# A change to a kernel

A Trainium2 kernel in raw Bass. Each change is traced through the code before it is run; then its result is given, and at the end why.

## The inputs

From the reference program:

~~~python
kernel_name = 'mk_prb_d1_jaxref_r4_b561d4'
_drawn_inputs = setup_inputs
def setup_inputs(seed: int=0):
    np.random.seed(seed)
    _w = jnp.asarray
    def _L0_attn_setup():
        import jax, jax.numpy as jnp
        import numpy as np
        D_MODEL = 512
        NUM_HEADS = 16
        DK = D_MODEL // NUM_HEADS
        key = jax.random.key(seed)
        kx, kq, kk, kv, ko = jax.random.split(key, 5)
        s = 1.0 / np.sqrt(D_MODEL)
        return {'x': jax.random.normal(kx, (4, 512, D_MODEL), dtype=jnp.float32), 'Wq': jax.random.normal(kq, (D_MODEL, D_MODEL), dtype=jnp.float32) * s, 'Wk': jax.random.normal(kk, (D_MODEL, D_MODEL), dtype=jnp.float32) * s, 'Wv': jax.random.normal(kv, (D_MODEL, D_MODEL), dtype=jnp.float32) * s, 'Wo': jax.random.normal(ko, (D_MODEL, D_MODEL), dtype=jnp.float32) * s}
    _L0_attn_in = _L0_attn_setup()
    def _L0_ffn_setup():
        import jax, jax.numpy as jnp
        import numpy as np
        B, S, H, I = (1, 64, 512, 1536)
        def _quantized_matmul(x, w, scale):
            wq = w.astype(jnp.float8_e4m3fn).astype(x.dtype)
            y = jnp.einsum('bsi,io->bso', x, wq)
            return y * scale
        key = jax.random.key(seed)
        ks = jax.random.split(key, 7)
        return {'x': jax.random.normal(ks[0], (B, S, H), dtype=jnp.float32), 'gate_w': jax.random.normal(ks[1], (H, I), dtype=jnp.float32) * 0.02, 'up_w': jax.random.normal(ks[2], (H, I), dtype=jnp.float32) * 0.02, 'down_w': jax.random.normal(ks[3], (I, H), dtype=jnp.float32) * 0.02, 'gate_scale': jax.random.uniform(ks[4], (I,), dtype=jnp.float32, minval=0.5, maxval=1.5), 'up_scale': jax.random.uniform(ks[5], (I,), dtype=jnp.float32, minval=0.5, maxval=1.5), 'down_scale': jax.random.uniform(ks[6], (H,), dtype=jnp.float32, minval=0.5, maxval=1.5)}
    _L0_ffn_in = _L0_ffn_setup()
    _d = {'L0_attn_x': _L0_attn_in['x'], 'L0_attn_Wq': _L0_attn_in['Wq'], 'L0_attn_Wk': _L0_attn_in['Wk'], 'L0_attn_Wv': _L0_attn_in['Wv'], 'L0_attn_Wo': _L0_attn_in['Wo'], 'L0_ffn_gate_w': _L0_ffn_in['gate_w'], 'L0_ffn_up_w': _L0_ffn_in['up_w'], 'L0_ffn_down_w': _L0_ffn_in['down_w'], 'L0_ffn_gate_scale': _L0_ffn_in['gate_scale'], 'L0_ffn_up_scale': _L0_ffn_in['up_scale'], 'L0_ffn_down_scale': _L0_ffn_in['down_scale']}
    _x0 = _d['L0_attn_x']
    _d['L0_attn_x'] = jax.random.normal(jax.random.fold_in(jax.random.key(seed), 1), (4, 1024, 512), dtype=_x0.dtype)
    del _x0
    return _d
def setup_inputs(seed=0):
    import zlib
    import numpy as np
    out = dict(_drawn_inputs(seed))
    spreads = {}
    factors = {}
    for name, (base, spread) in spreads.items():
        noise = np.random.default_rng([zlib.crc32(name.encode()), seed]).standard_normal(out[name].shape)
        drawn = base * np.exp(spread * noise) if base else spread * noise
        out[name] = jnp.asarray(drawn.astype(out[name].dtype))
    for name, factor in factors.items():
        out[name] = (out[name] * factor).astype(out[name].dtype)
    return out
~~~

## The kernel

This version passes the check below. Parts that the changes do not touch are left out, as marked.

~~~python
from contextlib import ExitStack
import concourse.bass as bass
from concourse import mybir
F32 = mybir.dt.float32
F16 = mybir.dt.float16
BF16 = mybir.dt.bfloat16
I32 = mybir.dt.int32
U32 = mybir.dt.uint32
ALU = mybir.AluOpType
ACT = mybir.ActivationFunctionType
AX = mybir.AxisListType
ds = bass.ds
P = 128
B, S, D = 4, 1024, 512
H, DK = 16, 32
INNER = 1536
KC = D // P
FC = INNER // P
NH = B * H
TILE = 512
NT = B * S // TILE
NB = TILE // P
QB = S // P
VE = 2 * DK + 2
VN = 2 * DK + 1
HI, LO = 0, 1
TERMS = ((HI, HI), (HI, LO), (LO, HI))
EPS = 1e-5
NEWTON = 3
GUESS = float(0x5F3759DF)
EXP_BITS = 0x7F800000
BF16_BITS = 0xFFFF0000
MSCALE = 1024.0
MASKED = -3.0e38
HEADS_PER_IT = 4
# ... lines 36 to 45 stand in the diff
M_UNITS = ([(i, 0, (i + 1) * P) for i in range(4)]
           + [(i, k0, (i + 1) * P - 512 if k0 else 512)
# ... lines 48 to 89 left out
def wait(eng, sem, value):
    if value > 0:
        eng.wait_ge(sem, value)
# ... lines 93 to 95 left out
    for dst, dram, parts in ((rows.q_st[i], rows.q_dram, (HI, LO, HI)), (rows.k_st[i], rows.k_dram, (HI, HI, LO))):
# ... lines 97 to 105 left out
def maxima_scores(nc, pe, rows, banks, m, i, units):
    part = slice(0, 3 * DK)
# ... lines 108 to 112 left out
def row_maxima(nc, dve, rows, banks, m, par, units):
    mx = rows.mx[par]
    for u in units:
# ... lines 116 to 121 left out
        src = banks[u % len(banks)][:, 0:w]
        at = mx[:, i:i + 1]
        if k0 + w == (i + 1) * P:
# ... lines 125 to 127 left out
            ins = nc.vector.tensor_tensor_reduce(
                out=rows.junk[u % 2][:, 0:w], in0=src, in1=rows.mask[:, 512 - w:512], scale=1.0,
                scalar=at if k0 else MASKED, op0=ALU.add, op1=ALU.max, accum_out=at)
        else:
            dve.wait_ge(rows.m_mm, NM * m + u + 1)
            ins = nc.vector.tensor_reduce(at, src, AX.X, ALU.max)
        ins.then_inc(rows.m_red, 1)
def high_maxima(nc, act, rows, m, par):
    act.wait_ge(rows.m_red, NM * (m + 1))
    wait(act, rows.mt_mm, m)
    nc.scalar.mul(rows.m_part[:, 0:8], rows.mx[par][:, :], -1.0 / MSCALE).then_inc(rows.m_hi, 1)
def low_maxima(nc, pool, rows, m, par):
    pool.wait_ge(rows.m_red, NM * (m + 1))
    nc.gpsimd.tensor_scalar(rows.m_neg[:, :], rows.mx[par][:, :], -1.0 / MSCALE, None, ALU.mult).then_inc(rows.m_neg_set, 1)
    pool.wait_ge(rows.m_neg_set, m + 1)
    pool.wait_ge(rows.m_hi, m + 1)
    nc.gpsimd.tensor_tensor(rows.m_part[:, 8:16], rows.m_neg[:, :], rows.m_part[:, 0:8],
                            ALU.subtract).then_inc(rows.m_lo, 1)
def turn_maxima(nc, pe, rows, misc, ident, m):
    pe.wait_ge(rows.m_lo, m + 1)
    nc.tensor.transpose(misc[0:16, 0:P // 2].bitcast(F16), rows.m_part[:, :], ident[:, :]).then_inc(rows.mt_mm, 1)
def copy_row(nc, dve, rows, misc, m, i, last_use):
    dve.wait_ge(rows.mt_mm, m + 1)
    wait(dve, rows.row_loaded[(i + 2) % 4], 16 * last_use)
    nc.vector.tensor_copy(rows.m_row[i % 2][:, :], misc[0:16, 0:P // 2].bitcast(F16)).then_inc(rows.mt_copied, 1)
def prepare(nc, x, weights, ffn, scales, xn_dram, keep, rows, bank):
    wo_t, wg8, wu8, wd8, ident, s_exp, c_out, half_gs, c_ff, ds_row = (
        keep[n] for n in ("wo_t", "wg8", "wu8", "wd8", "ident", "s_exp", "c_out", "half_gs", "c_ff", "ds_row"))
# ... lines 156 to 158 left out
    GC = INNER // 2
    DCOL = D // NT
    gate_v = gate_w.rearrange("(k p) (h f) -> k h p f", p=P, h=2)
    up_v = up_w.rearrange("(k p) (h f) -> k h p f", p=P, h=2)
    down_v = down_w.rearrange("(c p) (t o) -> t p c o", p=P, o=DCOL)
    with ExitStack() as ctx:
        def sb(name, shape, dt):
            return ctx.enter_context(nc.sbuf_tensor(name, shape, dt))
        def sem(name):
            return ctx.enter_context(nc.semaphore(name))
        w_raw = [sb(f"w_raw{m}", [P, KC, D], F32) for m in range(3)]
# ... lines 170 to 177 stand in the diff
        xn = sb("xn", [P, NB, D], F32)
        x_part = sb("x_part", [P, 2, NB, D], F16)
        x_t = [sb(f"x_t{i}", [P, 2, KC, TILE], F16) for i in range(2)]
        stats = sb("stats", [P, NB, 6], F32)
        mv = sb("mv", [P, NB, 2], F32)
        var = sb("var", [P, NB], F32)
        rstd = sb("rstd", [P, NB], F32)
# ... lines 185 to 193 stand in the diff
        bound = sb("bound", [P, 4], F32)
        gs = sb("gs", [P, FC], F32)
        us = sb("us", [P, FC], F32)
# ... lines 197 to 203 stand in the diff
        ones_ready = sem("ones_ready")
        pow_link = sem("pow_link")
        wspread = sem("wspread")
        wmax_mm = sem("wmax_mm")
        wpow_set = sem("wpow_set")
        winv_done = sem("winv_done")
        w_hi_done = sem("w_hi_done")
        w_lo_done = sem("w_lo_done")
        wt_mm = sem("wt_mm")
# ... lines 213 to 218 stand in the diff
        xt_mm = sem("xt_mm")
        xt_act = sem("xt_act")
        xt_dve = sem("xt_dve")
        proj_mm = sem("proj_mm")
# ... lines 223 to 229 stand in the diff
        ffspread = sem("ffspread")
        ffmax_mm = sem("ffmax_mm")
        fin_link = sem("fin_link")
        mask_zero = sem("mask_zero")
# ... lines 234 to 241 stand in the diff
        def has_next(t):
            return t < NT - 1
# ... lines 244 to 273 stand in the diff
            def tile(t, par):
                sp.wait_ge(xt_act, 2 * t + 2)
# ... lines 276 to 280 left out
                for c in range(8):
                    if (t, c) in HEADS_LOADED:
# ... lines 283 to 286 left out
                        if n < 2:
                            sp.wait_ge(v_stored, 16 * (S // TILE))
# ... lines 289 to 291 left out
                    dst = (q_dram if c < 4 else k_dram).rearrange(
                        "w (b c a) d (u t) -> b u c (a d) w t", b=B, c=KC, u=2)
                    sp.wait_ge(lo_done, 12 * t + c + 1)
                    sp.dma_start(dst[ds(t // 2, 1), ds(t % 2, 1), c % 4].rearrange("b u p w t -> p (b u w) t"),
# ... lines 296 to 314 stand in the diff
            nc.gpsimd.memset(ones[:, :], 1.0).then_inc(ones_ready, 1)
            nc.gpsimd.memset(ident[:, :], 0.0).then_inc(ident_zero, 1)
# ... lines 317 to 319 left out
            nc.gpsimd.memset(v_st[:, :, :, 2 * DK:VE], 1.0).then_inc(ones_set, 1)
            nc.gpsimd.memset(rows.mask[:, :], 0.0).then_inc(mask_zero, 1)
            pool.wait_ge(mask_zero, 1)
# ... lines 323 to 334 stand in the diff
            return bank[(2, 2, 5, 0)[m]][:, 0:P]
        def pair_of_pieces(n):
            return bank[(0, 1, 6, 7)[n]][:, :].bitcast(F16).rearrange("p (k o) -> p k o", k=2)
        @block.scalar
        def _(act):
            def x_high(t):
                act.wait_ge(xn_done, t + 1)
                wait(act, xt_mm, 4 * t)
                nc.scalar.copy(x_part[:, HI, :, :], xn[:, :, :]).then_inc(xhi_done, 1)
            def copy_weights(m):
                for n in (0, 2):
                    act.wait_ge(wt_mm, 4 * m + n + 1)
                    nc.scalar.copy(w_t[m][:, n // 2, 0:2, :], pair_of_pieces(n)).then_inc(wt_act, 1)
            def weights_high(m):
                act.wait_ge(winv_done, m + 1)
                wait(act, wt_mm, 4 * (m - 1))
                nc.scalar.activation(w_part[m % 2][:, HI, :, :], w_raw[m % 3][:, :, :], ACT.Copy,
                                     scale=w_inv[:, m:m + 1]).then_inc(w_hi_done, 1)
            def copy_x(t, par):
                for n in (0, 2):
                    act.wait_ge(xt_mm, 4 * t + n + 1)
# ... lines 356 to 363 stand in the diff
                for c in range(12):
                    for m in WEIGHTS_COPIED.get((t, c), ()):
                        copy_weights(m)
# ... lines 367 to 369 left out
                    if c < 8:
                        wait(act, qk_stored[c], 16 * t)
                        nc.scalar.copy(qk_st[c][:, HI, :], bank[2 + c % 4][:, :]).then_inc(hi_done, 1)
                    else:
                        wait(act, v_stored, 16 * t)
# ... lines 375 to 378 left out
                    if c == (7 if t == 0 else 4) and has_next(t):
                        x_high(t + 1)
                    if c == X_TURNED and has_next(t):
                        copy_x(t + 1, 1 - par)
# ... lines 383 to 422 stand in the diff
            def weights_max(m):
                at = slice(m, m + 1)
                dve.wait_ge(w_loaded[m], 16)
                nc.vector.tensor_reduce(w_max[:, at], w_raw[m % 3][:, :, :], AX.XY, ALU.max,
                                        apply_absolute_value=True).then_inc(pow_link, 1)
# ... lines 428 to 431 left out
                nc.vector.tensor_scalar(w_pow[:, at].bitcast(U32), w_max[:, at].bitcast(U32), EXP_BITS, None,
                                        ALU.bitwise_and).then_inc(pow_link, 1)
# ... lines 434 to 436 left out
                nc.vector.tensor_scalar(spread[:, m, :], ident[:, :], w_pow[:, at], None,
                                        ALU.mult).then_inc(wspread, 1)
            def weights_power(m):
                at = slice(m, m + 1)
                dve.wait_ge(wmax_mm, m + 1)
                nc.vector.tensor_reduce(w_max[:, at], wmax_bank(m), AX.X, ALU.max).then_inc(wpow_set, 1)
                dve.wait_ge(wpow_set, m + 1)
                nc.vector.tensor_copy(w_pow[:, at], w_max[:, at])
                nc.vector.reciprocal(w_inv[:, at], w_max[:, at]).then_inc(winv_done, 1)
            def weights_low(m):
                dve.wait_ge(w_hi_done, m + 1)
                nc.vector.scalar_tensor_tensor(w_part[m % 2][:, LO, :, :].rearrange("p c k -> p (c k)"),
                                               w_raw[m % 3][:, :, :].rearrange("p c k -> p (c k)"), w_inv[:, m:m + 1],
                                               w_part[m % 2][:, HI, :, :].rearrange("p c k -> p (c k)"),
                                               ALU.mult, ALU.subtract).then_inc(w_lo_done, 1)
            def copy_x(t, par):
                for n in (1, 3):
                    dve.wait_ge(xt_mm, 4 * t + n + 1)
                    wait(dve, xt_stored, 32 * (t - 1))
                    nc.vector.tensor_copy(x_t[par][:, n // 2, 2:4, :], pair_of_pieces(n)).then_inc(xt_dve, 1)
            for k_rows in rows.k_st:
                nc.vector.memset(k_rows[3 * DK:3 * DK + 2, :], MSCALE).then_inc(k_ones_set, 1)
            def first_x_low():
# ... lines 460 to 501 stand in the diff
                step(nc.vector.tensor_reduce(ff4[:, 3:4], us[:, :], AX.X, ALU.max, apply_absolute_value=True), 4)
                step(nc.vector.tensor_scalar(ff4g[:, :], ff4[:, :], 1.0 + 2.0 ** -6, None, ALU.mult), 5)
                step(nc.vector.tensor_scalar(ff4g[:, :].bitcast(U32), ff4g[:, :].bitcast(U32), BF16_BITS, None,
                                             ALU.bitwise_and), 6)
                dve.wait_ge(wmax_mm, 4)
# ... lines 507 to 512 stand in the diff
                step(nc.vector.tensor_scalar(bound[:, 0:2], ff4g[:, 0:2], 2.0 ** -9, 1.125 * D, ALU.add, ALU.mult), 8)
                step(nc.vector.tensor_tensor(bound[:, 0:2], bound[:, 0:2], ff4g[:, 2:4], ALU.mult), 9)
                step(nc.vector.tensor_tensor(bound[:, 2:3], bound[:, 0:1], bound[:, 1:2], ALU.mult), 10)
                step(nc.vector.tensor_scalar(bound[:, 2:3], bound[:, 2:3], 2.0 ** -50, 2.0 ** 100, ALU.max, ALU.min), 11)
                step(nc.vector.tensor_scalar(bound[:, 2:3].bitcast(U32), bound[:, 2:3].bitcast(U32), EXP_BITS, None,
                                             ALU.bitwise_and), 12)
                step(nc.vector.reciprocal(bound[:, 3:4], bound[:, 2:3]), 13)
                step(nc.vector.tensor_scalar(bound[:, 3:4], bound[:, 3:4], 2.0 ** 13, None, ALU.mult), 14)
                step(nc.vector.tensor_scalar(bound[:, 2:3], bound[:, 2:3], 2.0 ** -14, None, ALU.mult), 15)
                nc.vector.tensor_scalar(half_gs[:, :], gs[:, :], 0.5, None, ALU.mult)
                nc.vector.scalar_tensor_tensor(c_ff[:, :], gs[:, :], bound[:, 3:4], us[:, :], ALU.mult, ALU.mult)
                step(nc.vector.tensor_scalar(ds_row[:, :], ds_row[:, :], bound[:, 2:3], None, ALU.mult), 16)
            def factors_of_weights():
# ... lines 526 to 542 stand in the diff
                    if t == c == 0:
                        weights_low(1)
                    dve.wait_ge(hi_done, 12 * t + c + 1)
                    src = bank[2 + c % 4][:, :]
                    if c < 8:
                        nc.vector.tensor_tensor(qk_st[c][:, LO, :], src, qk_st[c][:, HI, :],
                                                ALU.subtract).then_inc(lo_done, 1)
                    else:
                        at = v_st[:, :, c - 8, :]
                        nc.vector.tensor_tensor(at[:, :, 0:DK], src.rearrange("p (h d) -> p h d", d=DK),
                                                at[:, :, DK:2 * DK], ALU.subtract).then_inc(lo_done, 1)
                    for what in plan.get(c, ()):
# ... lines 555 to 557 left out
                        elif name == "power":
                            weights_power(int(m))
                            if m == "3":
# ... lines 561 to 572 stand in the diff
                        head = t - (NT - 2)
# ... lines 574 to 580 left out
        def _(pe):
            def fill(n, part, signal):
                dst = pair_of_pieces(n)
# ... lines 584 to 589 left out
            def turn_weights(m, tiles):
                for n in range(4):
                    pe.wait_ge(w_hi_done if n < 2 else w_lo_done, m + 1)
                    wait(pe, wt_act if n % 2 == 0 else wt_dve, 2 * m + n // 2 - 1)
                    wait(pe, xt_act if n % 2 == 0 else xt_dve, 2 * tiles)
                    pe.wait_ge(wpow_set, m + 1)
                    fill(n, w_part[m % 2], wt_mm)
            def turn_x(t, matrices):
                for n in range(4):
                    pe.wait_ge(xhi_done if n < 2 else xlo_done, t + 1)
# ... lines 600 to 607 stand in the diff
                nc.tensor.matmul(wmax_bank(m), ones[:, :], spread[:, m, :], start=True, stop=True).then_inc(wmax_mm, 1)
            pe.wait_ge(ident_set, 1)
            pe.wait_ge(ones_ready, 1)
# ... lines 611 to 616 stand in the diff
                        pe.wait_ge(xt_act, 2 * t + 2)
                        pe.wait_ge(xt_dve, 2 * t + 2)
                    if t == 0 and c in (0, 3):
                        pe.wait_ge(wpow_set, 2 + c // 3)
                    if c % 4 == 0 and t == 0:
                        pe.wait_ge(wt_act, 2 * (c // 4 + 1))
                        pe.wait_ge(wt_dve, 2 * (c // 4 + 1))
                    wait(pe, lo_done, 12 * t + c - 3)
                    first = True
                    for wp, xp in TERMS:
                        for kc in range(KC):
# ... lines 628 to 635 left out
                            first = False
# ... lines 637 to 641 left out
                    if t >= NT - 2:
                        head = t - (NT - 2)
                        if c == min(EARLY_MAXIMA[head]):
                            pe.wait_ge(rows.q_loaded[head], 96)
                            wait(pe, rows.mt_copied, head)
                        maxima_scores(nc, pe, rows, early_banks, head, head, EARLY_MAXIMA[head].get(c, ()))
                        if head == 1 and c == 0:
                            turn_maxima(nc, pe, rows, bank[7], ident, 0)
                    if t == NT - 2 and c == X_TURNED - 1:
                        pe.wait_ge(rows.m_red, NM)
                    if c == X_TURNED - 1 and has_next(t):
                        turn_x(t + 1, 3 if t == 0 else 4)
            over_tiles(tile)
            pe.wait_ge(rows.m_red, 2 * NM)
            pe.wait_ge(ffspread, 1)
            nc.tensor.matmul(bank[0][:, :], ones[:, :], spread[:, :, :].rearrange("p n q -> p (n q)"), start=True,
                             stop=True).then_inc(ffmax_mm, 1)
            pe.wait_ge(k_ones_set, 3)
def attend(nc, x, out, xn_dram, keep, rows, bank):
    wo_t, wg8, wu8, wd8, ident, s_exp, c_out, half_gs, c_ff, ds_row = (
        keep[n] for n in ("wo_t", "wg8", "wu8", "wd8", "ident", "s_exp", "c_out", "half_gs", "c_ff", "ds_row"))
    x_v = x.rearrange("b (i p) d -> (b i) p d", p=P)
    out_v = out.rearrange("b (i p) d -> (b i) p d", p=P)
    with ExitStack() as ctx:
        def sb(name, shape, dt):
            return ctx.enter_context(nc.sbuf_tensor(name, shape, dt))
        def sem(name):
            return ctx.enter_context(nc.semaphore(name))
# ... lines 670 to 681 left out
        xt = sb("xt", [P, 2, KC, FT], F16)
        th = [sb(f"th{i}", [P, FT], F32) for i in range(2)]
        ga = sb("ga", [P, FT], F32)
# ... lines 685 to 691 stand in the diff
        o_half = o_bank[:, 0:QB // 2 * VN].rearrange("p (i e) -> p i e", e=VN)
        o_sum = o_bank[:, 512 - QB // 2 * DK:512].rearrange("p (i d) -> p i d", d=DK)
# ... lines 694 to 697 left out
        ones_set = sem("ones_set2")
# ... lines 699 to 727 left out
        def take_low(eng, ops, units, it, k, signal):
# ... lines 729 to 733 left out
            ops.tensor_tensor(probs[s % 2][:, LO, at], p32[k % RING][:, :], probs[s % 2][:, HI, at],
                              ALU.subtract).then_inc(signal, 1)
# ... lines 736 to 744 left out
        def _(sp):
            def load_tile(t):
                sp.dma_start(xt[:, :, :, :].rearrange("p w k t -> p (w k) t"),
                             xn_dram[ds(t, 1)].rearrange("a p w k t -> p (a w k) t")).then_inc(xt_loaded, 16)
# ... lines 749 to 751 left out
            def iteration(it, with_out):
                for s in range(HEADS_PER_IT):
                    n = 4 * it + s
                    wait(sp, e_mm, NE * n)
                    load_head(sp, rows, (n + 3) % NH, (s + 3) % 4)
                    wait(sp, pv_mm, 2 * (n - 1))
                    load_v(sp, rows, (n + 2) % NH, (s + 2) % 4)
# ... lines 759 to 764 stand in the diff
                    if with_out and s in (1, 2):
                        turn_attention(s - 1, it - LAG)
                    if s == 3:
                        sp.wait_ge(ff_mm, FC * (it + 1))
                        load_tile((it + 1) % NIT)
            def turn_attention(i, r):
                sp.wait_ge(split_done, 2 * r + i + 1)
                wait(sp, op_mm, 2 * r + i)
                sp.dma_start_transpose(a_t[:, :, :, :].rearrange("p w k t -> p (w k) t"),
                                       a_part[:, :, :].rearrange("p w d -> p (w d)")).then_inc(turned, 16)
            def store_out(b, i, r):
                sp.wait_ge(o_ready, 2 * r + i + 1)
                sp.dma_start(out_v[ds(b, 1)].rearrange("a p d -> p (a d)"), o_sb[i][:, :]).then_inc(out_stored[i], 16)
# ... lines 778 to 790 left out
        def _(pool):
            pool.sem_inc(res_done, 1)
            def add_down(i, t):
# ... lines 794 to 796 left out
                nc.gpsimd.tensor_tensor(at, ff_out[:, :], at, ALU.add).then_inc(res_done, 1)
            def low_of_attention(i, r, part, rows):
                pool.wait_ge(split_link, 2 * r + i + 1)
                nc.gpsimd.tensor_tensor(part[:, LO, :], rows, part[:, HI, :], ALU.subtract).then_inc(split_done, 1)
# ... lines 801 to 899 left out
        def _(dve):
            def normalise(n, half):
                batch, head = n // H, n % H
                dve.wait_ge(pv_mm, 2 * n + half + 1)
                nc.vector.tensor_copy(o_low[:, :, :], o_half[:, :, 0:DK])
                nc.vector.reciprocal(rsum[:, :], o_half[:, :, 2 * DK]).then_inc(o_link, 1)
                dve.wait_ge(o_link, 4 * n + 2 * half + 1)
                nc.vector.tensor_tensor(o_sum[:, :, :], o_half[:, :, DK:2 * DK], o_low[:, :, :],
                                        ALU.add).then_inc(o_link, 1)
                dve.wait_ge(o_link, 4 * n + 2 * half + 2)
                blocks = slice(half * QB // 2, (half + 1) * QB // 2)
                dst = attn[:, ds(batch % 2, 1), blocks, ds(head * DK, DK)].rearrange("p a i d -> p (a i) d")
                nc.vector.tensor_tensor(dst, o_sum[:, :, :],
                                        rsum[:, :].unsqueeze(2).broadcast_to([P, QB // 2, DK]),
                                        ALU.mult).then_inc(o_done, 1)
# ... lines 915 to 981 left out
        def _(pe):
# ... lines 983 to 1007 left out
            def feed_forward(h, f, it):
                if h == 0:
                    if f == 0:
                        pe.wait_ge(xt_loaded, 16 * (it + 1))
                    wait(pe, fu_done, FC * it + f - 1)
# ... lines 1013 to 1019 left out
            def down(i, piece, t):
                units = range(piece * FC // DOWN_PIECES, (piece + 1) * FC // DOWN_PIECES)
                if i == 0:
                    pe.wait_ge(fuse_lo, FC * t + units[-1] + 1)
# ... lines 1024 to 1029 left out
            def turn_attention(i, r, out, src):
                pe.wait_ge(split_done, 2 * r + i + 1)
                dst = out[:, :].bitcast(F16).rearrange("p (w k t) -> p w k t", w=2, k=KC)
# ... lines 1033 to 1037 left out
            def project(i, piece, r, out=misc, src=a_t):
                products = [(ap, wp, kc) for ap, wp in TERMS for kc in range(KC)]
                for m, (ap, wp, kc) in list(enumerate(products))[piece * 4:piece * 4 + 4]:
                    mm = nc.tensor.matmul(out[:, :], src[:, ap, kc, :], wo_t[:, wp, kc, :],
# ... lines 1042 to 1048 stand in the diff
                for s in range(HEADS_PER_IT):
                    n = 4 * it + s
                    for u in range(NE):
# ... lines 1052 to 1057 stand in the diff
                        maxima_scores(nc, pe, rows, m_bank, n + 2, (s + 2) % 4, M_STEP.get(u, ()))
                        if n > 0:
# ... lines 1060 to 1100 left out
            def last_turn(i, r):
                wait(pe, late_turned, late(i, r) - 1)
# ... lines 1103 to 1118 left out
def build(nc, x, wq, wk, wv, wo, gate_w, up_w, down_w, gate_s, up_s, down_s, out):
    q_dram = nc.dram_tensor("q_parts", (2, NH, DK, S), F16, kind="Internal").ap()
    k_dram = nc.dram_tensor("k_parts", (2, NH, DK, S), F16, kind="Internal").ap()
    v_dram = nc.dram_tensor("v_parts", (NH, P, QB, VE), F16, kind="Internal").ap()
    xn_dram = nc.dram_tensor("xn_parts", (NIT, P, 2, KC, FT), F16, kind="Internal").ap()
    with ExitStack() as ctx:
        def sb(name, shape, dt):
            return ctx.enter_context(nc.sbuf_tensor(name, shape, dt))
        def sem(name):
            return ctx.enter_context(nc.semaphore(name))
        bank = [ctx.enter_context(nc.psum_tensor(f"bank{i}", [P, 512], F32)) for i in range(8)]
        keep = {"wo_t": sb("wo_t", [P, 2, KC, D], F16), "wg8": sb("wg8", [P, KC, INNER], F16),
# ... lines 1131 to 1137 stand in the diff
        rows.k_st = [sb(f"k_st{i}", [3 * DK + 2, S], F16) for i in range(3)]
        rows.v_sb = [sb(f"v_sb{i}", [P, QB, VE], F16) for i in range(2)]
# ... lines 1140 to 1174 left out
~~~

## The check

Each version is built for the chip and then run in the instruction-level simulator with its race detector on. The run must end, and the outputs must be finite and agree with the reference within bounds. A version can fail by a data race, a semaphore race, a deadlock, NaN or inf, wrong values, a read of memory that it has not written, or a refusal by the build. The simulator fills memory that was never written with NaN and refuses most reads of bytes that still belong to an earlier tile. The race detector takes semaphore waits and drains, with what follows from them, as order. Queue order serves between TensorE's matmuls and transposes, except in the row-tile case below; on another engine it does not order a compute instruction's write after an earlier compute instruction's read, whatever the distance. It also counts as data races, when nothing orders them, two engines on one PSUM bank and 32-partition quadrant, reads included; two matmuls from different row tiles of one tiling mode into one bank and quadrant; and two Pool instructions in which different Q7 cores both read or both write the same 16 partitions, the cores being counted from each operand's start partition. A wait on an engine's compute instruction covers its earlier compute instructions. Most reads of SBUF or PSUM bytes last written under another tensor's name are refused, padding included.

## Change 1, to the kernel above

~~~diff
--- before.py
+++ after.py
@@ -36,10 +36,15 @@
 NIT = NH // HEADS_PER_IT
 LAG = S // (2 * P)
 FT = 2 * P
-WEIGHTS_SPLIT = {(0, 2): (2,), (1, 4): (3,)}
-WEIGHTS_COPIED = {(0, 3): (1,), (0, 5): (2,), (1, 8): (3,)}
-WMAX_SPREAD = {(0, 1): 2, (1, 3): 3}
+WEIGHTS_SPLIT = {(0, 2): (2,), (3, 11): (3,)}
+WEIGHTS_COPIED = {(0, 3): (1,), (0, 5): (2,), (5, 8): (3,)}
+WMAX_SPREAD = {(0, 1): 2, (3, 9): 3}
 X_TURNED = 10
+FF_PARTS = [(i, t) for t in range(NT) for i in range(3)]
+FF_LOADED = {(0, 11): ((0, 1), (1, 1)),
+             **{(t, 5): ((2, t),) for t in range(1, NT - 1)},
+             **{(t, 7): ((0, t + 1),) for t in range(1, NT - 1)},
+             **{(t, 11): ((1, t + 1),) for t in range(1, NT - 1)}, (NT - 1, 3): ((2, NT - 1),)}
 HEADS_LOADED = {(2, 3): 0, (2, 6): 1, (3, 3): 2}
 EARLY_MAXIMA = ({c: (2 * (c - 3), 2 * (c - 3) + 1) for c in range(3, 9)},
                 {c: (2 * (c - 2), 2 * (c - 2) + 1) for c in range(2, 8)})
@@ -170,8 +175,12 @@
         w_part = [sb(f"w_part{i}", [P, 2, KC, D], F16) for i in range(2)]
         w_t = [sb(f"w_t{m}", [P, 2, KC, D], F16) for m in range(3)] + [wo_t]
         w_max = sb("w_max", [P, 4], F32)
-        ones = sb("ones", [P, P], BF16)
-        spread = sb("spread", [P, 4, P], BF16)
+        room = keep["res"][:, :, :].rearrange("p a d -> p (a d)")
+        v_st = room[:, 0:H * NB * VE // 2].bitcast(F16).rearrange("p (h k e) -> p h k e", h=H, k=NB)
+        cmag = room[:, 2112:2112 + GC]
+        raw_down = room[:, 2880:2880 + GC]
+        spread = room[:, 3648:3904].bitcast(BF16).rearrange("p (n q) -> p n q", q=P)
+        ones = room[:, 3904:3968].bitcast(BF16)
         w_pow = sb("w_pow", [P, 4], F32)
         w_inv = sb("w_inv", [P, 4], F32)
         x_in = sb("x_in", [P, NB, D], F32)
@@ -185,9 +194,8 @@
         nt0 = sb("nt0", [P, NB], F32)
         nt1 = sb("nt1", [P, NB], F32)
         qk_st = [sb(f"qk_st{i}", [P, 2, TILE], F16) for i in range(8)]
-        v_st = sb("v_st", [P, H, NB, VE], F16)
-        raw = sb("raw", [P, 3, GC], F32)
-        cmag = sb("cmag", [P, GC], F32)
+        v_stored = keep["v_stored"]
+        raw = sb("raw", [P, 2, GC], F32)
         ff_max = sb("ff_max", [P, 2, NT], F32)
         ff4 = sb("ff4", [P, 4], F32)
         ff4g = sb("ff4g", [P, 4], F32)
@@ -197,7 +205,7 @@
         w_loaded = [sem(f"w_loaded{m}") for m in range(4)]
         small_loaded = sem("small_loaded")
         x_loaded = sem("x_loaded")
-        ffw_loaded = sem("ffw_loaded")
+        ffw_loaded = [sem(f"ffw_loaded{i}") for i in range(3)]
         ident_set = sem("ident_set")
         ident_zero = sem("ident_zero")
         ones_set = sem("ones_set")
@@ -213,6 +221,7 @@
         wt_act = sem("wt_act")
         wt_dve = sem("wt_dve")
         ln_link = sem("ln_link")
+        factor_link = sem("factor_link")
         xn_done = sem("xn_done")
         xhi_done = sem("xhi_done")
         xlo_done = sem("xlo_done")
@@ -223,7 +232,6 @@
         hi_done = sem("hi_done")
         lo_done = sem("lo_done")
         qk_stored = [sem(f"qk_stored{i}") for i in range(8)]
-        v_stored = sem("v_stored")
         xt_stored = sem("xt_stored")
         round_link = sem("round_link")
         rounded = sem("rounded")
@@ -234,8 +242,7 @@
         mask_set = sem("mask_set")
         k_ones_set = sem("k_ones_set")
         block = ctx.enter_context(nc.Block())
-        LINKS = 4 + 4 * NEWTON
-        ROUND_LINKS = 3
+        FACTOR_LINKS = 2 + 4 * NEWTON
         def over_tiles(tile):
             for t in range(NT):
                 tile(t, t % 2)
@@ -244,30 +251,34 @@
         early_banks = (bank[0], bank[1], bank[6], bank[7])
         @block.sync
         def _(sp):
-            def load_ffn_weights(t):
-                for i, src in enumerate((gate_v, up_v)):
+            def load_ffn_part(i, t):
+                wait(sp, rounded, FF_PARTS.index((i, t - 1)) + 1 if t else 0)
+                if i < 2:
                     sp.dma_start(raw[:, i:i + 1, :],
-                                 src[ds(t // 2, 1), ds(t % 2, 1)].rearrange("k h p f -> p (k h) f")
-                                 ).then_inc(ffw_loaded, 16)
-                sp.dma_start(raw[:, 2, :].rearrange("p (c o) -> p c o", c=FC),
-                             down_v[ds(t, 1)].rearrange("a p c o -> p (a c) o")).then_inc(ffw_loaded, 16)
+                                 (gate_v, up_v)[i][ds(t // 2, 1), ds(t % 2, 1)].rearrange("k h p f -> p (k h) f")
+                                 ).then_inc(ffw_loaded[i], 16)
+                else:
+                    sp.dma_start(raw_down[:, :].rearrange("p (c o) -> p c o", c=FC),
+                                 down_v[ds(t, 1)].rearrange("a p c o -> p (a c) o")).then_inc(ffw_loaded[i], 16)
+            def load_scales():
+                gate_s, up_s, down_s = scales
+                with nc.allow_non_contiguous_dma(reason="two vectors of 1536 scales"):
+                    sp.dma_start(gs[:, :], gate_s.rearrange("(c p) -> p c", p=P)).then_inc(small_loaded, 16)
+                    sp.dma_start(us[:, :], up_s.rearrange("(c p) -> p c", p=P)).then_inc(small_loaded, 16)
+                sp.dma_start(ds_row[:, :], down_s.rearrange("(a d) -> a d", a=1).broadcast_to([P, D])).then_inc(
+                    small_loaded, 16)
             def load_x(t):
                 wait(sp, xn_done, t)
                 sp.dma_start(x_in[:, :, :], x_v[ds(t, 1)].rearrange("a p k d -> p (a k) d")).then_inc(x_loaded, 16)
             def load_weights(m):
                 sp.dma_start(w_raw[m % 3][:, :, :], weights[m].rearrange("(c p) k -> p c k", p=P)
                              ).then_inc(w_loaded[m], 16)
+            load_x(0)
             for m in range(3):
                 load_weights(m)
-                if m in (0, 2):
-                    load_x(m // 2)
-            load_ffn_weights(0)
-            gate_s, up_s, down_s = scales
-            with nc.allow_non_contiguous_dma(reason="two vectors of 1536 scales"):
-                sp.dma_start(gs[:, :], gate_s.rearrange("(c p) -> p c", p=P)).then_inc(small_loaded, 16)
-                sp.dma_start(us[:, :], up_s.rearrange("(c p) -> p c", p=P)).then_inc(small_loaded, 16)
-            sp.dma_start(ds_row[:, :], down_s.rearrange("(a d) -> a d", a=1).broadcast_to([P, D])).then_inc(
-                small_loaded, 16)
+            load_x(1)
+            for i in range(3):
+                load_ffn_part(i, 0)
             sp.wait_ge(w_hi_done, 1)
             sp.wait_ge(w_lo_done, 1)
             load_weights(3)
@@ -296,19 +307,21 @@
                                  qk_st[c][:, :, :]).then_inc(qk_stored[c], 16)
                     if c == (6 if t == 0 else 3) and t < NT - 2:
                         load_x(t + 2)
+                    for i, r in FF_LOADED.get((t, c), ()):
+                        load_ffn_part(i, r)
                 if t == 0:
                     sp.wait_ge(ones_set, 1)
                 sp.wait_ge(lo_done, 12 * t + 12)
                 vdst = v_dram.rearrange("(b h) p (u k) e -> b u p h (k e)", b=B, u=2)
                 sp.dma_start(vdst[ds(t // 2, 1), ds(t % 2, 1)].rearrange("b u p h e -> p (b u h) e"),
                              v_st[:, :, :, :].rearrange("p h k e -> p h (k e)")).then_inc(v_stored, 16)
-                if has_next(t):
-                    sp.wait_ge(rounded, 3 * (t + 1))
-                    load_ffn_weights(t + 1)
+                for i, r in FF_LOADED.get((t, 11), ()):
+                    load_ffn_part(i, r)
+                if t == 1:
+                    load_scales()
             over_tiles(tile)
             for i in range(8):
                 sp.wait_ge(qk_stored[i], 16 * NT)
-            sp.wait_ge(v_stored, 16 * NT)
             sp.wait_ge(xt_stored, 16 * 2 * NT)
         @block.gpsimd
         def _(pool):
@@ -323,12 +336,30 @@
             nc.gpsimd.affine_select(out=rows.mask[:, 512 - P:512], in_=rows.mask[:, 512 - P:512],
                                     compare_op=ALU.is_ge, fill=MASKED, base=0, pattern=[[-1, P]],
                                     channel_multiplier=1).then_inc(mask_set, 1)
+            def link(ins, n):
+                ins.then_inc(factor_link, 1)
+                pool.wait_ge(factor_link, n)
+            def norm_factor(t):
+                pool.wait_ge(ln_link, 2 * (t + 1))
+                n = FACTOR_LINKS * t + 1
+                link(nc.gpsimd.tensor_scalar(var[:, :], mv[:, :, 1], EPS, None, ALU.add), n)
+                link(nc.gpsimd.tensor_scalar(rstd[:, :].bitcast(I32), var[:, :].bitcast(I32), -0.5, GUESS,
+                                             ALU.mult, ALU.add), n + 1)
+                for i in range(NEWTON):
+                    n = FACTOR_LINKS * t + 3 + 4 * i
+                    link(nc.gpsimd.tensor_tensor(nt0[:, :], rstd[:, :], rstd[:, :], ALU.mult), n)
+                    link(nc.gpsimd.tensor_tensor(nt1[:, :], nt0[:, :], var[:, :], ALU.mult), n + 1)
+                    link(nc.gpsimd.tensor_scalar(nt0[:, :], nt1[:, :], -0.5, 1.5, ALU.mult, ALU.add), n + 2)
+                    link(nc.gpsimd.tensor_tensor(rstd[:, :], rstd[:, :], nt0[:, :], ALU.mult), n + 3)
             def x_low(t):
                 pool.wait_ge(xhi_done, t + 1)
                 wait(pool, xt_mm, 4 * t)
-                nc.gpsimd.tensor_tensor(x_part[:, LO, :, :], xn[:, :, :], x_part[:, HI, :, :],
-                                        ALU.subtract).then_inc(xlo_done, 1)
+                for i in range(NB):
+                    last = nc.gpsimd.tensor_tensor(x_part[:, LO, i, :], xn[:, i, :], x_part[:, HI, i, :], ALU.subtract)
+                last.then_inc(xlo_done, 1)
+            norm_factor(0)
             for t in range(1, NT):
+                norm_factor(t)
                 x_low(t)
             low_maxima(nc, pool, rows, 0, 0)
         def wmax_bank(m):
@@ -356,8 +387,8 @@
                     wait(act, xt_stored, 32 * (t - 1))
                     nc.scalar.copy(x_t[par][:, n // 2, 0:2, :], pair_of_pieces(n)).then_inc(xt_act, 1)
             weights_high(0)
+            x_high(0)
             copy_weights(0)
-            x_high(0)
             copy_x(0, 0)
             weights_high(1)
             def tile(t, par):
@@ -383,40 +414,31 @@
             over_tiles(tile)
         @block.vector
         def _(dve):
-            def link(ins, n):
-                ins.then_inc(ln_link, 1)
-                dve.wait_ge(ln_link, n)
             def norm_statistics(t):
                 dve.wait_ge(x_loaded, 16 * (t + 1))
+                wait(dve, factor_link, FACTOR_LINKS * t)
                 for i in range(NB):
                     last = nc.vector.bn_stats(stats[:, i, :], x_in[:, i, :])
                 last.then_inc(ln_link, 1)
-                dve.wait_ge(ln_link, LINKS * t + 1)
+                dve.wait_ge(ln_link, 2 * t + 1)
                 for i in range(NB):
                     last = nc.vector.bn_aggr(mv[:, i, :], stats[:, i, :])
-                link(last, LINKS * t + 2)
-            def norm_factor(t):
-                n = LINKS * t + 3
-                link(nc.vector.tensor_scalar(var[:, :], mv[:, :, 1], EPS, None, ALU.add), n)
-                link(nc.vector.tensor_scalar(rstd[:, :].bitcast(I32), var[:, :].bitcast(I32), -0.5, GUESS,
-                                             ALU.mult, ALU.add), n + 1)
-                for i in range(NEWTON):
-                    n = LINKS * t + 5 + 4 * i
-                    link(nc.vector.tensor_tensor(nt0[:, :], rstd[:, :], rstd[:, :], ALU.mult), n)
-                    link(nc.vector.tensor_tensor(nt1[:, :], nt0[:, :], var[:, :], ALU.mult), n + 1)
-                    link(nc.vector.tensor_scalar(nt0[:, :], nt1[:, :], -0.5, 1.5, ALU.mult, ALU.add), n + 2)
-                    link(nc.vector.tensor_tensor(rstd[:, :], rstd[:, :], nt0[:, :], ALU.mult), n + 3)
+                last.then_inc(ln_link, 1)
             def normalise(t):
                 wait(dve, xhi_done, t)
                 wait(dve, xlo_done, t)
+                dve.wait_ge(factor_link, FACTOR_LINKS * (t + 1))
+                dve.wait_ge(ln_link, 2 * (t + 1))
                 for i in range(NB):
                     last = nc.vector.tensor_scalar(xn[:, i, :], x_in[:, i, :], mv[:, i, 0:1], rstd[:, i:i + 1],
                                                    ALU.subtract, ALU.mult)
                 last.then_inc(xn_done, 1)
+            def copy_weight_piece(m, n):
+                dve.wait_ge(wt_mm, 4 * m + n + 1)
+                nc.vector.tensor_copy(w_t[m][:, n // 2, 2:4, :], pair_of_pieces(n)).then_inc(wt_dve, 1)
             def copy_weights(m):
                 for n in (1, 3):
-                    dve.wait_ge(wt_mm, 4 * m + n + 1)
-                    nc.vector.tensor_copy(w_t[m][:, n // 2, 2:4, :], pair_of_pieces(n)).then_inc(wt_dve, 1)
+                    copy_weight_piece(m, n)
             def step(ins, n):
                 ins.then_inc(fin_link, 1)
                 dve.wait_ge(fin_link, n)
@@ -460,42 +482,49 @@
                 dve.wait_ge(xhi_done, 1)
                 nc.vector.tensor_tensor(x_part[:, LO, :, :], xn[:, :, :], x_part[:, HI, :, :],
                                         ALU.subtract).then_inc(xlo_done, 1)
+            norm_statistics(0)
             weights_max(0)
             weights_power(0)
-            norm_statistics(0)
+            normalise(0)
             weights_low(0)
-            norm_factor(0)
-            copy_weights(0)
-            normalise(0)
+            copy_weight_piece(0, 1)
+            first_x_low()
+            copy_weight_piece(0, 3)
+            copy_x(0, 0)
             weights_max(1)
-            first_x_low()
             weights_power(1)
-            copy_x(0, 0)
-            def round_weights(t, i):
-                n = 3 * ROUND_LINKS * t + ROUND_LINKS * i
-                part, mag = raw[:, i:i + 1, :], cmag[:, :].unsqueeze(1)
-                dve.wait_ge(ffw_loaded, 48 * (t + 1))
+            def raw_part(i):
+                return raw[:, i, :] if i < 2 else raw_down[:, :]
+            def magnitude(p):
+                i, t = FF_PARTS[p]
+                part = raw_part(i)
+                dve.wait_ge(ffw_loaded[i], 16 * (t + 1))
                 if i < 2:
-                    nc.vector.tensor_reduce(ff_max[:, i, ds(t, 1)], part, AX.XY, ALU.max, apply_absolute_value=True)
-                wait(dve, rounded, 3 * t + i)
-                nc.vector.tensor_scalar(mag.bitcast(U32), part.bitcast(U32), EXP_BITS, None, ALU.bitwise_and
+                    nc.vector.tensor_reduce(ff_max[:, i, ds(t, 1)], part, AX.X, ALU.max,
+                                            apply_absolute_value=True)
+                wait(dve, rounded, p)
+                nc.vector.tensor_scalar(cmag[:, :].bitcast(U32), part.bitcast(U32), EXP_BITS, None,
+                                        ALU.bitwise_and).then_inc(round_link, 1)
+            def add_step_of(p):
+                i, t = FF_PARTS[p]
+                dve.wait_ge(round_link, 3 * p + 1)
+                nc.vector.tensor_scalar(cmag[:, :], cmag[:, :], 2.0 ** -6, 2.0 ** 119, ALU.max, ALU.mult
                                         ).then_inc(round_link, 1)
-                dve.wait_ge(round_link, n + 1)
-                nc.vector.tensor_scalar(mag, mag, 2.0 ** -6, 2.0 ** 119, ALU.max, ALU.mult).then_inc(round_link, 1)
-                dve.wait_ge(round_link, n + 2)
-                nc.vector.scalar_tensor_tensor(part, mag, 1.5 * 2.0 ** -99, part, ALU.mult, ALU.add
-                                               ).then_inc(round_link, 1)
-                dve.wait_ge(round_link, n + 3)
+                dve.wait_ge(round_link, 3 * p + 2)
+                nc.vector.scalar_tensor_tensor(raw_part(i), cmag[:, :], 1.5 * 2.0 ** -99, raw_part(i), ALU.mult,
+                                               ALU.add).then_inc(round_link, 1)
+            def take_step_off(p):
+                i, t = FF_PARTS[p]
+                dve.wait_ge(round_link, 3 * p + 3)
+                mag, part = cmag[:, :], raw_part(i)
                 if i < 2:
-                    dst = (wg8, wu8)[i][:, :, :].rearrange("p k (h f) -> p (k h) f", h=2)[:, ds(t, 1), :]
-                    nc.vector.scalar_tensor_tensor(dst, mag, -1.5 * 2.0 ** -99, part, ALU.mult, ALU.add
-                                                   ).then_inc(rounded, 1)
+                    dst = (wg8, wu8)[i][:, :, :].rearrange("p k (h f) -> p (k h) f", h=2)[:, t, :]
                 else:
-                    nc.vector.scalar_tensor_tensor(
-                        wd8[:, :, ds(t * DCOL, DCOL)], cmag[:, :].rearrange("p (c o) -> p c o", c=FC),
-                        -1.5 * 2.0 ** -99, raw[:, 2, :].rearrange("p (c o) -> p c o", c=FC),
-                        ALU.mult, ALU.add).then_inc(rounded, 1)
-            def feed_forward_factors():
+                    dst = wd8[:, :, t * DCOL:(t + 1) * DCOL]
+                    mag, part = mag.rearrange("p (c o) -> p c o", c=FC), part.rearrange("p (c o) -> p c o", c=FC)
+                nc.vector.scalar_tensor_tensor(dst, mag, -1.5 * 2.0 ** -99, part, ALU.mult, ALU.add
+                                               ).then_inc(rounded, 1)
+            def feed_forward_maxima():
                 dve.wait_ge(small_loaded, 48)
                 nc.vector.tensor_reduce(ff4[:, 0:2], ff_max[:, :, :], AX.X, ALU.max)
                 nc.vector.tensor_reduce(ff4[:, 2:3], gs[:, :], AX.X, ALU.max, apply_absolute_value=True)
@@ -507,6 +536,7 @@
                 for i in range(4):
                     last = nc.vector.tensor_scalar(spread[:, i, :], ident[:, :], ff4g[:, i:i + 1], None, ALU.mult)
                 last.then_inc(ffspread, 1)
+            def feed_forward_factors():
                 dve.wait_ge(ffmax_mm, 1)
                 step(nc.vector.tensor_reduce(ff4g[:, :], bank[0][:, :].rearrange("p (n q) -> p n q", q=P), AX.X,
                                              ALU.max), 7)
@@ -526,17 +556,21 @@
                 step(nc.vector.tensor_tensor(s_exp[:, :], w_pow[:, 0:1], w_pow[:, 1:2], ALU.mult), 1)
                 step(nc.vector.tensor_scalar(s_exp[:, :], s_exp[:, :], float(DK) ** -0.5, None, ALU.mult), 2)
                 step(nc.vector.tensor_tensor(c_out[:, :], w_pow[:, 2:3], w_pow[:, 3:4], ALU.mult), 3)
-            first_tile = {0: ("max 2",), 1: ("power 2",), 3: ("low 2",), 4: ("statistics",), 5: ("factor",),
-                          6: ("normalise",), 7: ("round 0",), 8: ("round 1",), 9: ("round 2",)}
-            second_tile = {0: ("statistics",), 1: ("factor",), 2: ("normalise", "max 3"), 4: ("power 3",),
-                           5: ("low 3", "round 0"), 7: ("round 1",), 8: ("round 2",)}
-            other_tile = {0: ("statistics",), 1: ("factor",), 2: ("normalise",), 4: ("round 0",),
-                          6: ("round 1",), 8: ("round 2",)}
-            before_last = {0: ("statistics",), 1: ("factor",), 2: ("normalise",), 4: ("round 0",),
-                           6: ("round 1",), 9: ("round 2",)}
-            last_tile = {4: ("round 0",), 6: ("round 1",), 8: ("round 2",), 11: ("feed-forward factors",)}
+            first_tile = {0: ("max 2",), 1: ("power 2",), 2: ("statistics",), 3: ("low 2",), 4: ("normalise",),
+                          6: ("magnitude 0",), 7: ("add 0",), 8: ("off 0", "magnitude 1"), 9: ("add 1",), 11: ("off 1",)}
+            last_tile = {0: ("magnitude 20", "add 20"), 1: ("off 20",), 2: ("magnitude 21",), 3: ("add 21",),
+                         4: ("off 21", "magnitude 22"), 5: ("add 22",), 6: ("off 22",), 7: ("magnitude 23", "add 23"),
+                         8: ("off 23",), 9: ("maxima",), 11: ("factors",)}
+            def plan_of(t):
+                if t in (0, NT - 1):
+                    return last_tile if t else first_tile
+                a, b, c = (f"{3 * t - 1 + i}" for i in range(3))
+                return {0: ("statistics",), 1: ("magnitude " + a,), 2: ("normalise",), 3: ("add " + a,),
+                        4: ("off " + a, "magnitude " + b), 5: ("add " + b,), 6: ("off " + b,), 7: ("magnitude " + c,),
+                        8: ("add " + c,), 9: ("off " + c,),
+                        11: {2: ("max 3",), 3: ("power 3",), 4: ("low 3",)}.get(t, ())}
             def tile(t, par):
-                plan = {0: first_tile, 1: second_tile, NT - 2: before_last, NT - 1: last_tile}.get(t, other_tile)
+                plan = plan_of(t)
                 for c in range(12):
                     for m in WEIGHTS_COPIED.get((t, c), ()):
                         copy_weights(m)
@@ -561,12 +595,18 @@
                                 factors_of_weights()
                         elif name == "low":
                             weights_low(int(m))
-                        elif name == "feed-forward":
+                        elif name == "maxima":
+                            feed_forward_maxima()
+                        elif name == "factors":
                             feed_forward_factors()
-                        elif name == "round":
-                            round_weights(t, int(m))
+                        elif name == "magnitude":
+                            magnitude(int(m))
+                        elif name == "add":
+                            add_step_of(int(m))
+                        elif name == "off":
+                            take_step_off(int(m))
                         elif has_next(t):
-                            {"statistics": norm_statistics, "factor": norm_factor, "normalise": normalise}[name](t + 1)
+                            {"statistics": norm_statistics, "normalise": normalise}[name](t + 1)
                     if c == X_TURNED and has_next(t):
                         copy_x(t + 1, 1 - par)
                     if t >= NT - 2:
@@ -600,8 +640,6 @@
                     wait(pe, wt_act if n % 2 == 0 else wt_dve, 2 * matrices - 1 + n // 2 if matrices == 1 else
                          2 * matrices)
                     wait(pe, xt_act if n % 2 == 0 else xt_dve, 2 * t + n // 2 - 1)
-                    if t == 0 and n == 2:
-                        spread_max(1)
                     fill(n, x_part, xt_mm)
             def spread_max(m):
                 pe.wait_ge(wspread, m + 1)
@@ -611,6 +649,7 @@
             spread_max(0)
             turn_weights(0, 0)
             turn_x(0, 1)
+            spread_max(1)
             def tile(t, par):
                 for c in range(12):
                     if c == 0:
@@ -685,7 +724,7 @@
         fu = [sb(f"fu{i}", [P, FT], F32) for i in range(FU)]
         fuse = sb("fuse", [P, 2, FC, FT], F16)
         ff_out = sb("ff_out", [P, D], F32)
-        res = sb("res", [P, QB, D], F32)
+        res = keep["res"]
         o_sb = [sb(f"o_sb{i}", [P, D], F32) for i in range(2)]
         st_bank, m_bank = bank[0:2], bank[2:4]
         o_bank, ff_bank, misc = bank[4], bank[5:7], bank[7]
@@ -759,6 +798,7 @@
                     if with_out and s in (2, 3):
                         store_out(2 * (it - LAG) + s - 2, s - 2, it - LAG)
                     if s == 3:
+                        sp.wait_ge(keep["v_stored"], 16 * NT)
                         sp.dma_start(res[:, ds(it % 4 * 2, 2), :],
                                      x_v[ds(2 * it, 2)].rearrange("a p d -> p a d")).then_inc(xb_loaded, 16)
                     store_row(sp, rows, (s + 1) % 4, n + 2)
@@ -1042,7 +1082,6 @@
                                           start=(m == 0), stop=(m == len(products) - 1))
                 if piece == PROJ_PIECES - 1:
                     mm.then_inc(op_mm, 1)
-            pe.wait_ge(ones_set, 1)
             def iteration(it, with_out):
                 first = it == 0
                 r = it - LAG
@@ -1052,6 +1091,8 @@
                         k = s * NE + u
                         if u == 0:
                             pe.wait_ge(row_loaded[s], 16 * (it + 1))
+                        if s == 3 and u == 0 and first:
+                            pe.wait_ge(ones_set, 1)
                         scores(n, s, u)
                         if u == 1:
                             pe.wait_ge(q_loaded[(s + 2) % 4], 96 * ((it + 1) if s < 2 else (it + 2)))
@@ -1131,7 +1172,8 @@
                 "wu8": sb("wu8", [P, KC, INNER], F16), "wd8": sb("wd8", [P, FC, D], F16),
                 "ident": sb("ident", [P, P], F16), "s_exp": sb("s_exp", [P, 1], F32),
                 "c_out": sb("c_out", [P, 1], F32), "half_gs": sb("half_gs", [P, FC], F32),
-                "c_ff": sb("c_ff", [P, FC], F32), "ds_row": sb("ds_row", [P, D], F32)}
+                "c_ff": sb("c_ff", [P, FC], F32), "ds_row": sb("ds_row", [P, D], F32),
+                "res": sb("res", [P, QB, D], F32), "v_stored": sem("v_stored")}
         rows = Rows()
         rows.q_dram, rows.k_dram, rows.v_dram = q_dram, k_dram, v_dram
         rows.q_st = [sb(f"q_st{i}", [3 * DK + 2, S], F16) for i in range(3)]
~~~

### Trace

1. The hunks in order.
- Constants: matrix 3 moves, split (1,4)->(3,11), copied (1,8)->(5,8), spread (1,3)->(3,9). `FF_PARTS` and `FF_LOADED` are new.
- `v_st`, `cmag`, `raw_down`, `spread` and `ones` become views of `keep["res"]`; `raw` loses a plane.
- `ffw_loaded` becomes three semaphores; `factor_link` is new; `v_stored` moves to `keep`; `FACTOR_LINKS` = 14.
- SP: part-wise feed-forward loads, new start order, later scale loads, final `v_stored` wait removed.
- Pool: `norm_factor` arrives, and `x_low` is in four pieces.
- ACT: `x_high(0)` goes before `copy_weights(0)`.
- DVE: new `ln_link` counts, start order, three-stage rounding, new plans.
- PE: `spread_max(1)` goes after `turn_x(0, 1)`.
- attend: `res` from `keep`, `v_stored` wait before the `res` load, `ones_set` wait moved.
- build: two `keep` entries.

2. Views of `room`, 8*512 = 4096 fp32 wide. `v_st` takes 16*4*66/2 = 2112, so 0..2112. `cmag` is 2112..2880, `raw_down` 2880..3648, `spread` 3648..3904 (512 bf16), `ones` 3904..3968 (128 bf16). Nothing overlaps and all of it carries the name `res`. The prepare phase gains 16384 - (8448+3072+3072+1024+256) = 512 bytes. The row tensors in lines 1140 to 1174 are left out, so the total cannot be formed.

3. Does the removed end wait on `v_stored` expose a `v_dram` read or a `res` write? Early heads wait for `16 * (S // TILE)` = 32, which covers batch 0. In attend, iteration 0 loads V of heads 2 to 5, all batch 0. At s = 3 SP waits for 128 before writing `res` and before any head of batch 1. DVE's accesses to `v_st` end with `lo_done` 96, which SP waits for before its last store of `v_st`; DVE's readers of the other views of `res` finish before `ffspread`, and PE's `ffmax_mm` matmul follows that and precedes every `e_mm` SP waits on. Closed.

4. Start-up, followed for a cycle. DVE: statistics 0, max 0, power 0, normalise 0, low 0, piece (0,1), x low 0, piece (0,3), `copy_x(0,0)`, max 1, power 1. Pool's `norm_factor(0)` needs `ln_link` 2, which statistics 0 gives; it ends at `factor_link` 14, which normalise 0 needs. PE's `turn_weights(0,0)` needs high and low of matrix 0; neither waits on a later item. `turn_x(0,1)` at n=0 and n=1 needs `wt_act` and `wt_dve` 1; at n=2 it needs `xlo_done` 1 and `wt_act` 2; at n=3 `wt_dve` 2. DVE gives piece (0,1), x low, piece (0,3) in that order. ACT has `x_high(0)` before its copies, so x low is not held. `spread_max(1)` then serves power 1. Bank 2 was read by power 0, and PE waited `wpow_set` 1 in `turn_weights`. The start closes.

5. Norm chain reuse. Pool rewrites `rstd` for t after `ln_link` 2(t+1), whose DVE producer follows normalise(t-1), the last reader. DVE rewrites `mv` after `factor_link` 14t and after its own `ln_link` 2t+1, which covers normalise(t-1). The operands are SBUF, legal for Pool. Closed.

6. Rounding. Part p makes three `round_link` counts and one `rounded`; `add_step_of` waits 3p+1 and 3p+2, `take_step_off` 3p+3, and `magnitude` waits `rounded` p before reusing `cmag`. Part 0: load, magnitude at (0,6), off at (0,8). Middle p=12=(0,4): loaded at (3,7) after `rounded` 10 (off 9 at (3,6)), used at (4,4). Last p=23=(2,7): loaded at (7,3) after `rounded` 21 (off 20 at (7,1)), used at (7,7). No cycle here.

7. Matrices 1 and 2 in tile 0. Max 2 at c=0, PE spread at (0,1), power 2 at c=1, high 2 at (0,2), low 2 at c=3, copies at (0,5). By the end of tile 0, ACT has run `copy_weights` for m = 0, 1, 2, two increments each, so `wt_act` = 6; DVE gives `wt_dve` = 6 likewise.

8. Matrix 3 is late now: do any waits still count on its early copy? In PE's `tile`, unchanged: `turn_x(t + 1, 3 if t == 0 else 4)` at c == `X_TURNED - 1` = 9. In `turn_x`, the wait on `wt_act if n % 2 == 0 else wt_dve` has value `2 * matrices` when `matrices` is not 1.
- t=0: `turn_x(1, 3)` waits for 6. Met by step 7.
- t=1: `turn_x(2, 4)` waits for `wt_act` >= 8 at n=0.
Counts 7 and 8 come from `copy_weights(3)`, since only `copy_weights` on ACT increments `wt_act`. The old table ran it at (1,8), before (1,9), so the old count held. The new table runs it at (5,8).

9. Can ACT reach (5,8) while PE is held at (1,9)? ACT in tile 1 takes c=10 work from PE: the block 10 matmuls are issued after PE's `turn_x(2, 4)` at the end of c=9. ACT's `copy_x(2, ...)` also needs `xt_mm` 9, which PE's `fill(0, ...)` inside that same call gives. So ACT stops in tile 1, `wt_act` stays at 6, and PE waits for 8. DVE waits for `hi_done` of block 10, and SP behind it for `lo_done`. The cycle holds on every schedule. The left-out PE lines 637 to 641 cannot raise `wt_act`, whose increment is on an ACT copy in printed code.

10. Does another path produce matrix 3 sooner? Max 3 is in the plan of tile 2 at c=11, power 3 in tile 3, low 3 in tile 4. All lie beyond the stall, so none helps.

11. Bank 0, further on: `spread_max(3)` at (3,9) targets `bank[0]`, and `turn_x(4, 4)` at the same c writes `bank[0]` again, while power 3 reads it at (3,11). PE has no printed `wpow_set` wait in `turn_x`. That would be a second fault, but it lies in tile 3, never reached.

12. Weighing. The certain fault, met first, is in tile 1: PE waits for `wt_act` 8 while the two missing increments are scheduled in tile 5, behind PE's own progress. The bank 0 overwrite ranks after it. A space refusal from 512 more bytes is only possible. Forecast: the run stops in a deadlock.

Verdict before the run: it deadlocks (chance of passing: 3 in 100).

### Result

The version deadlocked.

~~~text
DeadlockException: Deadlock detected!
simulate(): machine quiescent with 18 timeline(s) still parked — deadlock:
  core 0 I-120: parked on SemWait { wait: SyncWait { sync_type: semaphore, id: 153, ant_name: Some("lo_done"), wait_mode: sem_ge_imm, wait_value: Some(24), wait_reg: None }, receive_overhead_ns: 0 }
  core 0 I-1223: parked on SemWait { wait: SyncWait { sync_type: semaphore, id: 152, ant_name: Some("hi_done"), wait_mode: sem_ge_imm, wait_value: Some(23), wait_reg: None }, receive_overhead_ns: 7 }
  core 0 I-2353: parked on SemWait { wait: SyncWait { sync_type: semaphore, id: 141, ant_name: Some("wt_act"), wait_mode: sem_ge_imm, wait_value: Some(8), wait_reg: None }, receive_overhead_ns: 12 }
  core 0 I-451: parked on SemWait { wait: SyncWait { sync_type: semaphore, id: 143, ant_name: Some("ln_link"), wait_mode: sem_ge_imm, wait_value: Some(8), wait_reg: None }, receive_overhead_ns: 35 }
[cut]
~~~

## Trying a fix

Steps 8 and 9: I-2353 is PE parked on `wt_act` 8 in `turn_x(2, 4)`; I-1223 is DVE on `hi_done` 23. The count must be 6 until tile 5. Step 11's bank 0 overwrite also needs `spread_max(3)` after tile 4's `xt_act` wait. The message is cut.

~~~diff
--- before.py
+++ after.py
@@ -39,5 +39,5 @@
 WEIGHTS_SPLIT = {(0, 2): (2,), (3, 11): (3,)}
 WEIGHTS_COPIED = {(0, 3): (1,), (0, 5): (2,), (5, 8): (3,)}
-WMAX_SPREAD = {(0, 1): 2, (3, 9): 3}
+WMAX_SPREAD = {(0, 1): 2, (4, 0): 3}
 X_TURNED = 10
 FF_PARTS = [(i, t) for t in range(NT) for i in range(3)]
@@ -690,5 +690,5 @@
                         pe.wait_ge(rows.m_red, NM)
                     if c == X_TURNED - 1 and has_next(t):
-                        turn_x(t + 1, 3 if t == 0 else 4)
+                        turn_x(t + 1, 3 if t < 5 else 4)
             over_tiles(tile)
             pe.wait_ge(rows.m_red, 2 * NM)
~~~

Six copies exist by the end of tile 0; the eighth comes at (5,8), before the first wait for 8. At (4,0) PE has waited `xt_act` 10, so bank 0 is free. DVE's power 3 reads it before the `lo_done` that PE awaits ahead of `turn_x(5, 3)`. PE reaches (4,0) with `lo_done` 45, so power 3 closes no cycle. The risk is the left-out placement of `spread_max`, `turn_weights` and `weights_high`. Chance of passing: 83 in 100.

The patched version passed the check.

The run confirms that the patched version completes with agreeing outputs; it was not run on a chip. The `matrices` hunk cures the fault. The need of the `(4, 0)` hunk is argued from the printed code and not proven by a run; it also rests on left-out lines for the place of the `spread_max` call. With it, DVE's power 3 at `(3, 11)` waits for PE in tile 4. Spreading and reading before PE's `turn_x` at `(3, 9)` was another choice.

## Why change 1 failed

The rule comes from the code and the message: a `wait_ge` needs increments that are not queued behind itself. Before the change, `(1, 8): (3,)` delivered counts 7 and 8 before the call at block 9 of tile 1, so `2 * matrices` with 4 matrices could be met there. A chip would hang too (not run); the Trainium skill, under "Debugging Trainium Hangs", lists unsatisfiable semaphore waits as a cause.

The trace in hindsight. Steps 8 and 9 decided it, and both hold. The results confirm that start-up and tile 0 run through (steps 4 and 7), and that the space doubt of step 2 was no refusal. Step 2 left the total open because of left-out lines; step 9 set left-out PE lines aside with a reason.

Step 11's bank 0 overwrite was not reached in the failing run. Moving the spread to `(4, 0)` does not touch the reported deadlock.

To carry over. When a schedule table moves a producer to a later tile, recount every cumulative wait on its semaphore, also in unchanged lines whose argument, like `matrices` here, assumes the old position. Then check whether the moved increments lie behind the waiter.
